# A change to a kernel

A Trainium2 kernel in raw Bass. Each change is traced through the code before it is run; then its result is given, and at the end why.

## The inputs

From the reference program:

~~~python
kernel_name = 'mk_seq_postln_d4_jaxref_r8_7db9e2'
~~~

The reference program's inputs, by name, type and shape:

~~~text
L0_attn_x: float32 [16, 256, 128]
L0_attn_wq_w: float32 [128, 128]
L0_attn_wq_b: float32 [128]
L0_attn_wk_w: float32 [128, 128]
L0_attn_wk_b: float32 [128]
L0_attn_wv_w: float32 [128, 128]
L0_attn_wv_b: float32 [128]
L0_attn_wo_w: float32 [128, 128]
L0_attn_wo_b: float32 [128]
L0_ffn_gate_w: float32 [128, 8]
L0_ffn_gate_b: float32 [8]
L0_ffn_w1: float32 [8, 128, 512]
L0_ffn_b1: float32 [8, 512]
L0_ffn_w2: float32 [8, 512, 128]
L0_ffn_b2: float32 [8, 128]
L1_attn_W_q: float32 [128, 128]
L1_attn_W_dkv: float32 [128, 32]
L1_attn_W_uk: float32 [32, 128]
L1_attn_W_uv: float32 [32, 128]
L1_attn_W_o: float32 [128, 128]
L1_attn_ln_gamma: float32 [32]
L1_attn_ln_beta: float32 [32]
L1_ffn_W_r: float32 [128, 128]
L1_ffn_W_k: float32 [128, 128]
L1_ffn_W_v: float32 [128, 128]
L1_ffn_mu_r: float32 [128]
L1_ffn_mu_k: float32 [128]
L2_attn_bv_q: float32 [16, 8]
L2_attn_bv_k: float32 [16, 8]
L2_attn_bv_v: float32 [16, 8]
L2_ffn_Wg: float32 [128, 8]
L2_ffn_W1: float32 [8, 128, 256]
L2_ffn_b1: float32 [8, 256]
L2_ffn_W2: float32 [8, 256, 128]
L2_ffn_b2: float32 [8, 128]
L3_attn_w_qkv: float32 [384, 128]
L3_attn_b_qkv: float32 [384]
L3_attn_w_o: float32 [128, 128]
L3_attn_b_o: float32 [128]
L3_ffn_W1: float32 [128, 512]
L3_ffn_b1: float32 [512]
L3_ffn_W2: float32 [512, 128]
L3_ffn_b2: float32 [128]
~~~

## The kernel

This version passes the check below. Parts that the changes do not touch are left out, as marked.

~~~python
from contextlib import ExitStack
import numpy as np
import concourse.bass as bass
from concourse import mybir
F32 = mybir.dt.float32
F32R = mybir.dt.float32r
BF16 = mybir.dt.bfloat16
ALU = mybir.AluOpType
ACT = mybir.ActivationFunctionType
AX = mybir.AxisListType
P = 128
B = 16
T = 2
L = T * P
NH = 16
HD = P // NH
G = 4
ROWS = P // G
MAX_HI = 3 * HD
MAX_LO = MAX_HI + 1
LAT = 32
NE = 8
EPS = 1e-5
MASKED = -1e30
class Event:
    def __init__(self, sem, per, base):
        self.sem, self.per, self.base = sem, per, base
    def at(self, seq, n=None):
        return seq * self.per + (self.base + (self.per if n is None else n))
# ... lines 30 to 42 left out
        act.wait_ge(e["xt_ps"].sem, count)
    act.copy(c.xin[:, par], c.X[:, s]).then_inc(e["xin"].sem, 1)
class Core:
# ... lines 46 to 48 left out
        sb = self.sb
        self.made = self.sem("constants_made")
        self.X = sb("X", [P, B, T, P])
        self.ident = sb("ident", [P, P])
        self.ident_r = sb("ident_r", [P, P], F32R)
        self.ident_b = sb("ident_b", [P, P], BF16)
        self.mask_f = sb("mask_f", [P, 2, P])
# ... lines 56 to 62 left out
        self.A = ctx.enter_context(nc.psum_tensor("A", [P, 2, 512], F32))
        self.S = ctx.enter_context(nc.psum_tensor("S", [P, 2, 2, 512], F32))
        self.O = ctx.enter_context(nc.psum_tensor("O", [P, 2, 512], F32))
        self.xin = sb("xin", [P, 2, T, P])
        self.xT = sb("xT", [P, L])
        self.xres = sb("xres", [P, T, P])
        self.res = sb("res", [P, T, P])
        self.stats = sb("stats", [P, T, 6])
        self.mv = sb("mv", [P, T, 2])
        self.ve = sb("ve", [P, T])
        self.rstd = sb("rstd", [P, T])
        self.trig = sb("trig", [P, 2, 2, L])
        self.t12 = sb("t12", [P, 2, 2, L])
        self.rot = sb("rot", [P, 2, L])
        self.hi = sb("hi", [P, 2, L], F32R)
        self.lo = sb("lo", [P, 2, L], F32R)
        self.QS = sb("QS", [P, 2, G, L], F32R)
        self.KS = sb("KS", [P, 2, G, L], F32R)
# ... lines 81 to 85 left out
        self.OT = sb("OT", [P, G, L])
        self.rinv = sb("rinv", [P, T, G, G])
        self.ctx_sb = sb("ctx_sb", [P, T, P])
        self.ctxT = sb("ctxT", [P, L])
    def sb(self, name, shape, dt=F32):
        return self.ctx.enter_context(self.nc.sbuf_tensor(name, shape, dt))
    def sem(self, name):
        return self.ctx.enter_context(self.nc.semaphore(name))
    def events(self, **per):
        for k in per:
            if k not in self.signals:
                self.signals[k] = [self.sem(k), 0]
        out = {k: Event(*[self.signals[k][0], v, self.signals[k][1]]) for k, v in per.items()}
        for k, v in per.items():
            self.signals[k][1] += v * B
        return out
LN_EVENTS = dict(res=1, bn=2, mv=2, ve=1, rstd=1, x=2)
# ... lines 103 to 105 left out
            dve.wait_ge(e["res"].sem, e["res"].at(s))
        dve.bn_stats(c.stats[:, t, :], c.res[:, t, :]).then_inc(e["bn"].sem, 1)
# ... lines 108 to 110 left out
        dve.wait_ge(e["bn"].sem, count)
        dve.bn_aggr(c.mv[:, t, :], c.stats[:, t, :]).then_inc(e["mv"].sem, 1)
# ... lines 113 to 115 left out
    pool.wait_ge(e["mv"].sem, count)
    pool.tensor_tensor(c.ve[:], c.mv[:, :, 1], c.eps[:], ALU.add).then_inc(e["ve"].sem, 1)
    count = held(pool, e["ve"].at(s))
    pool.wait_ge(c.made, 1)
    pool.wait_ge(e["ve"].sem, count)
    pool.tensor_tensor(c.rstd[:], c.ve[:], c.minus_half[:], ALU.pow).then_inc(e["rstd"].sem, 1)
def norm_write(c, e, dve, s):
    dve.wait_ge(e["rstd"].sem, e["rstd"].at(s))
# ... lines 124 to 127 left out
    def __init__(self, c, name, kind, layer, w):
        self.c, self.kind, self.layer, self.w = c, kind, layer, w
        ev = dict(xin=1, xt_ps=1, xt=1, v_ps=1, v=T, hi=1, lo=1, qst_ps=1, qs=1, kst_ps=1, ks=1,
                  p2=6, probs=6, pv=2, ot=2, ctx_ps=1, ctx=2, out_ps=1, xres=1, **LN_EVENTS)
        if kind == "sigmoid":
            ev.update(rot=2, add=1)
        else:
            ev.update(proj_ps=2, t12=4, rot=1, p1=6, rmax=6, mhi=1, m=1, mx_ps=2, qm=2,
                      rinv=2, ctxt_ps=1, ctxt=1)
        if kind == "latent":
            ev.update(lat_ps=1, lbn=T, lmv=T, lve=1, lrstd=1, lnorm=T, lscale=T, lat=T, latt_ps=1, latt=1)
        self.e = c.events(**ev)
        self.rest = None
        self.v_bank = c.O[:, 0] if kind == "latent" else c.A[:, 1]
        self.scale = HD ** -0.5 if kind != "sigmoid" else 2 * HD ** -0.5
# ... lines 143 to 148 left out
                pool.wait_ge(e["xt_ps"].sem, count)
# ... lines 150 to 154 left out
            pool.tensor_copy(c.xin[:, par], c.X[:, s]).then_inc(e["xin"].sem, 1)
# ... lines 156 to 159 left out
                pool.wait_ge(e["res"].sem, count)
# ... lines 161 to 163 left out
                pool.tensor_copy(c.xres[:], c.X[:, s]).then_inc(e["xres"].sem, 1)
# ... lines 165 to 189 left out
        c, e, w, kind = self.c, self.e, self.w, self.kind
        soft = kind != "sigmoid"
        def x_transposes(s, par):
            pe.wait_ge(e["xin"].sem, e["xin"].at(s))
# ... lines 194 to 197 left out
            mm.then_inc(e["xt_ps"].sem, 1)
        def latent(s, par):
            pe.wait_ge(e["xt"].sem, e["xt"].at(s))
# ... lines 201 to 212 left out
            pe.wait_ge(e["xt"].sem, e["xt"].at(s))
# ... lines 214 to 232 left out
                pe.wait_ge(e["xt"].sem, e["xt"].at(s))
# ... lines 234 to 244 left out
                pe.wait_ge(e["hi"].sem, e["hi"].at(s))
                pe.wait_ge(e["lo"].sem, e["lo"].at(s))
                if soft:
                    pe.wait_ge(e["t12"].sem, e["t12"].at(s))
                else:
                    pe.wait_ge(e["xt"].sem, e["xt"].at(s))
# ... lines 251 to 321 left out
        def weighted(s, par, pr, has_front=True):
# ... lines 323 to 333 left out
                    pe.wait_ge(e["res"].sem, e["res"].at(s - 1))
# ... lines 335 to 345 left out
        def out_transposes(s, has_front, last=False):
# ... lines 347 to 350 left out
                    pe.wait_ge(e["xt"].sem, e["xt"].at(s + 2))
# ... lines 352 to 364 left out
        def output(s, par, last=False):
# ... lines 366 to 500 left out
        c, e, w, kind = self.c, self.e, self.w, self.kind
        soft = kind != "sigmoid"
        def x_copy(s):
            act.wait_ge(e["xt_ps"].sem, e["xt_ps"].at(s))
# ... lines 505 to 509 left out
                    act.wait_ge(e["rot"].sem, e["rot"].at(s - 1))
            act.copy(c.xT[:], c.A[:, 0, 0:L]).then_inc(e["xt"].sem, 1)
# ... lines 512 to 517 left out
            act.wait_ge(e["rot"].sem, e["rot"].at(s))
            if begun(s - 1):
                act.wait_ge(e["kst_ps"].sem, e["kst_ps"].at(s - 1))
            act.copy(c.hi[:], c.rot[:]).then_inc(e["hi"].sem, 1)
# ... lines 522 to 605 left out
        c, e, w, kind = self.c, self.e, self.w, self.kind
# ... lines 607 to 631 left out
                dve.wait_ge(e["xin"].sem, e["xin"].at(s))
# ... lines 633 to 652 left out
                    dve.wait_ge(e["rot"].sem, e["rot"].at(s - 1))
# ... lines 654 to 658 left out
                                                 ALU.add, ALU.mult).then_inc(e["t12"].sem, 1)
                dve.wait_ge(e["t12"].sem, e["t12"].at(s))
                if begun(s - 1):
                    dve.wait_ge(e["lo"].sem, e["lo"].at(s - 1))
                if begun(s - 1):
                    dve.wait_ge(e["hi"].sem, e["hi"].at(s - 1))
                dve.tensor_tensor(c.rot[:], c.t12[:, 0], c.t12[:, 1], ALU.add).then_inc(e["rot"].sem, 1)
            else:
                dve.wait_ge(e["xt"].sem, e["xt"].at(s))
                if begun(s - 1):
                    dve.wait_ge(e["lo"].sem, e["lo"].at(s - 1))
                if begun(s - 1):
                    dve.wait_ge(e["hi"].sem, e["hi"].at(s - 1))
                for j in range(2):
                    dve.tensor_scalar(c.rot[:, j, :], c.xT[:], w["sqk"][:, j:j + 1], None,
                                      ALU.mult).then_inc(e["rot"].sem, 1)
        def round_lo(s):
            dve.wait_ge(e["hi"].sem, e["hi"].at(s))
# ... lines 677 to 679 left out
                dve.wait_ge(e["rot"].sem, e["rot"].at(s))
            dve.tensor_tensor(c.lo[:], c.rot[:], c.hi[:].bitcast(F32), ALU.subtract).then_inc(e["lo"].sem, 1)
# ... lines 682 to 734 left out
                    dve.wait_ge(e["add"].sem, e["add"].at(s - 1))
# ... lines 736 to 746 left out
            dve.wait_ge(e["xres"].sem, e["xres"].at(s))
# ... lines 748 to 751 left out
                dve.tensor_tensor(c.res[:], out, c.xres[:], ALU.add).then_inc(e["res"].sem, 1)
# ... lines 753 to 755 left out
                   .then_inc(e["add"].sem, 1)
                dve.wait_ge(e["add"].sem, e["add"].at(s))
                dve.tensor_tensor(c.res[:], c.ctxT[:].rearrange("p (t d) -> p t d", t=T), c.xres[:], ALU.add)\
                   .then_inc(e["res"].sem, 1)
# ... lines 760 to 832 left out
    def __init__(self, c, name, w):
        self.c, self.w = c, w
        self.e = c.events(zero=1, xin=1, xt_ps=1, xt=1, mixed=2, xk=1, xr=1, k_ps=1, relu=1, act=1,
                          r_ps=1, v_ps=1, gate=1, gated=1, xres=1, **LN_EVENTS)
# ... lines 837 to 840 left out
    def pool(self, pool):
        c, e = self.c, self.e
        def tail(s, par):
            if begun(s - 1):
                count = held(pool, e["res"].at(s - 1))
                pool.wait_ge(c.made, 1)
                pool.wait_ge(e["res"].sem, count)
            pool.tensor_copy(c.xres[:], c.X[:, s]).then_inc(e["xres"].sem, 1)
            norm_rstd(c, e, pool, s)
        def step(k, par, has_tail, has_front):
            if has_tail:
                tail(k - 1, 1 - par)
        pipeline(pool, lambda s, par: None, step, tail)
# ... lines 854 to 856 left out
            pe.wait_ge(e["xin"].sem, e["xin"].at(s))
            if begun(s - 2):
                pe.wait_ge(e["xt"].sem, e["xt"].at(s - 2))
# ... lines 860 to 969 left out
    def __init__(self, c, name, w):
        self.c, self.w = c, w
        self.e = c.events(xin=1, xt_ps=1, xt=1, q_ps=1, q=1, kv_ps=1, kv=T, g_ps=1, g=1,
                          o_ps=1, o=1, out_ps=1, xres=1, **LN_EVENTS)
    banks = ChannelMix.banks
    def pool(self, pool):
        c, e, w = self.c, self.e, self.w
        def tail(s, par):
            if begun(s - 1):
                count = held(pool, e["res"].at(s - 1))
                pool.wait_ge(c.made, 1)
                pool.wait_ge(e["res"].sem, count)
            pool.tensor_tensor(c.xres[:], c.X[:, s], w["bo"][:].unsqueeze(1).broadcast_to((P, T, P)), ALU.add).then_inc(e["xres"].sem, 1)
            norm_rstd(c, e, pool, s)
        def step(k, par, has_tail, has_front):
            if has_tail:
                tail(k - 1, 1 - par)
        pipeline(pool, lambda s, par: None, step, tail)
# ... lines 988 to 1020 left out
        def output(s, par):
            b = self.banks(par)
            pe.wait_ge(e["o"].sem, e["o"].at(s))
            for t in range(T):
                mm = pe.matmul(b[2][:, t * P:(t + 1) * P], w["oT"][:, t * P:(t + 1) * P], w["wo"][:], start=True, stop=True)
            mm.then_inc(e["out_ps"].sem, 1)
# ... lines 1027 to 1108 left out
class Mlp:
    def __init__(self, c, name, w, out):
        self.c, self.w, self.out = c, w, out
        self.e = c.events(xin=1, xt_ps=1, xt=1, h_ps=2, ha=2, hd=2, y_ps=1, xres=1, stored=16, **LN_EVENTS)
    banks = ChannelMix.banks
    def pool(self, pool):
        c, e, w = self.c, self.e, self.w
        def tail(s, par):
            if begun(s - 1):
                count = held(pool, e["res"].at(s - 1))
                pool.wait_ge(c.made, 1)
                pool.wait_ge(e["res"].sem, count)
            pool.tensor_tensor(c.xres[:], c.X[:, s], w["b2"][:].unsqueeze(1).broadcast_to((P, T, P)), ALU.add).then_inc(e["xres"].sem, 1)
            norm_rstd(c, e, pool, s)
        def step(k, par, has_tail, has_front):
            if has_tail:
                tail(k - 1, 1 - par)
        pipeline(pool, lambda s, par: None, step, tail)
    def sync(self, sp):
        c, e = self.c, self.e
        with sp.Fori(0, B) as s:
            sp.wait_ge(e["x"].sem, e["x"].at(s))
            sp.dma_start(self.out[s].rearrange("(t p) d -> p t d", t=T), c.X[:, s]).then_inc(e["stored"].sem, 16)
        sp.wait_ge(e["stored"].sem, e["stored"].at(B - 1))
# ... lines 1133 to 1172 left out
    def act(self, act):
# ... lines 1174 to 1182 left out
        def middle(s, par):
# ... lines 1184 to 1186 left out
            for j in range(2):
                act.activation(w["h"][:, par, j], self.banks(par)[2][:, j * L:(j + 1) * L], ACT.Relu,
                               bias=w["b1"][:, j:j + 1]).then_inc(e["ha"].sem, 1)
# ... lines 1190 to 1224 left out
class Experts:
    def __init__(self, c, name, layer, w):
# ... lines 1227 to 1231 left out
        self.e = c.events(xin=1, xt_ps=1, xt=1, lg_ps=1, d=1, ex=1, gate=self.NG, sc=1, z=T, z_ps=1, zT=1,
                          wt_ps=1, wt=1, b_ps=1, acc0=1, zhi=1, zlo=1, h_ps=NE, ha=NE * self.NA, hd=NE * self.ND,
                          y_ps=NE, acc=NE - 1, xres=1, **LN_EVENTS)
        c, hidden = self.c, w["hidden"]
# ... lines 1236 to 1282 left out
    def pe(self, pe):
        c, e, w, NJ = self.c, self.e, self.w, self.NJ
# ... lines 1285 to 1317 left out
        def hidden(s, par, x):
# ... lines 1319 to 1332 left out
            for j in range(NJ):
                bank, col = self.place(j)
                out, chunk = c.S[:, x % 2, bank, col:col + L], slice(j * P, (j + 1) * P)
# ... lines 1336 to 1339 left out
        def output(s, x):
            pe.wait_ge(e["ha"].sem, e["ha"].at(s, (x + 1) * self.NA))
            if self.ND:
                pe.wait_ge(e["hd"].sem, e["hd"].at(s, (x + 1) * self.ND))
            if x >= 2:
                pe.wait_ge(e["acc"].sem, e["acc"].at(s, x - 1))
            else:
                added = e["acc"] if x == 0 else e["res"]
                if begun(s - 1):
                    pe.wait_ge(added.sem, added.at(s - 1))
            for t in range(T):
                for j in range(NJ):
                    mm = pe.matmul(c.O[:, x % 2, t * P:(t + 1) * P], w["h"][:, x % 2, j, t * P:(t + 1) * P],
                                   w["w2"][:, x * NJ + j], start=j == 0, stop=j == NJ - 1)
            mm.then_inc(e["y_ps"].sem, 1)
# ... lines 1355 to 1370 left out
    def act(self, act):
# ... lines 1372 to 1401 left out
        def relu(s, x):
            act.wait_ge(e["h_ps"].sem, e["h_ps"].at(s, x + 1))
            if x >= 2:
                act.wait_ge(e["y_ps"].sem, e["y_ps"].at(s, x - 1))
            else:
                if begun(s - 1):
                    act.wait_ge(e["y_ps"].sem, e["y_ps"].at(s - 1, NE + x - 1))
            for j in range(self.NA):
                bank, col = self.place(j)
                act.activation(w["h"][:, x % 2, j], c.S[:, x % 2, bank, col:col + L], ACT.Relu,
                               bias=w["b1"][:, x * self.NJ + j:x * self.NJ + j + 1]).then_inc(e["ha"].sem, 1)
# ... lines 1413 to 1421 left out
    def dve(self, dve):
        c, e, w, NJ = self.c, self.e, self.w, self.NJ
        def bc(col):
            return col.unsqueeze(2).broadcast_to((P, T, NE))
        def gate(s, par, part):
            n = (0, 2, 5, 9, 13, 17)[part]
            def link(ins):
                nonlocal n
                n += 1
                ins.then_inc(e["gate"].sem, 1)
                count = held(dve, e["gate"].at(s, n))
                dve.wait_ge(c.made, 1)
                dve.wait_ge(e["gate"].sem, count)
            if part == 0:
                dve.wait_ge(e["lg_ps"].sem, e["lg_ps"].at(s))
                lg = c.A[:, 1, 0:T * NE].rearrange("p (t x) -> p t x", x=NE)
# ... lines 1438 to 1458 left out
        def blend_one(s, par, part, link):
            v1, v2, i1, i2 = picks()
# ... lines 1461 to 1480 left out
        def blend_two(s, par, part, link):
            v1, v2, i1, i2 = picks()
            iota = w["iota"][:].unsqueeze(1).broadcast_to((P, T, NE))
# ... lines 1484 to 1493 left out
            else:
                sc_free(s)
                dve.tensor_tensor(w["sc"][:, par], w["oh"][:, 4], bc(w["g"][:, 1]), ALU.mult).then_inc(e["sc"].sem, 1)
        def sc_free(s):
            if begun(s - 2):
                dve.wait_ge(e["wt_ps"].sem, e["wt_ps"].at(s - 2))
            if begun(s - 2):
                dve.wait_ge(e["res"].sem, e["res"].at(s - 2))
        def start_sum(s):
            dve.wait_ge(e["b_ps"].sem, e["b_ps"].at(s))
            dve.wait_ge(e["xres"].sem, e["xres"].at(s))
            dve.tensor_tensor(w["acc0"][:].rearrange("p t d -> p (t d)"), c.A[:, 1, 0:L],
                              c.xres[:].rearrange("p t d -> p (t d)"), ALU.add).then_inc(e["acc0"].sem, 1)
        def relu(s, x):
            dve.wait_ge(e["h_ps"].sem, e["h_ps"].at(s, x + 1))
            if x >= 2:
                dve.wait_ge(e["y_ps"].sem, e["y_ps"].at(s, x - 1))
            else:
                if begun(s - 1):
                    dve.wait_ge(e["y_ps"].sem, e["y_ps"].at(s - 1, NE + x - 1))
            for j in range(self.NA, NJ):
                bank, col = self.place(j)
                dve.tensor_scalar(w["h"][:, x % 2, j], c.S[:, x % 2, bank, col:col + L], w["b1"][:, x * NJ + j:x * NJ + j + 1],
                                  0.0, ALU.add, ALU.max).then_inc(e["hd"].sem, 1)
        def add(s, par, x):
            dve.wait_ge(e["y_ps"].sem, e["y_ps"].at(s, x + 1))
# ... lines 1520 to 1529 left out
            for t in range(T):
                ins = dve.scalar_tensor_tensor(dst[:, t, :], c.O[:, x % 2, t * P:(t + 1) * P], w["sc"][:, par, t, x:x + 1],
                                               src[:, t, :], ALU.mult, ALU.add)
            ins.then_inc((e["res"] if x == NE - 1 else e["acc"]).sem, 1)
        def low(s, par):
            dve.wait_ge(e["zhi"].sem, e["zhi"].at(s))
            if begun(s - 2):
                dve.wait_ge(e["h_ps"].sem, e["h_ps"].at(s - 2))
# ... lines 1538 to 1544 left out
        def step(k, par, has_tail, has_front):
            for x in range(NE):
# ... lines 1547 to 1550 left out
                if x > 0:
                    add(k, par, x - 1)
                if has_front and x == 6:
                    gate(k + 1, 1 - par, 5)
                if has_front and x == 7:
                    low(k + 1, 1 - par)
                if x == 1 and has_tail:
                    norm_write(c, e, dve, k - 1)
            add(k, par, NE - 1)
            norm_stats(c, e, dve, k)
# ... lines 1561 to 1566 stand in the diff
        sb = c.sb
        loads = {n: [] for n in ("consts", "l0", "x0", "x", "moe0", "l1", "l2", "moe2", "l3")}
        def load(group, dst, src):
            loads[group].append((dst, src))
            return dst
        def row(name):
            return d[name].rearrange("(o n) -> o n", o=1).broadcast_to((P, d[name].shape[0]))
        raw_spread = c.probs[:, 0:2].rearrange("p n b g l -> p (n b g l)")[:, 0:4 * G * P]
        load("consts", c.ident[:], d["ident"])
# ... lines 1576 to 1582 left out
        def carve(shapes, at=0):
            got = {}
            for name, shape in shapes.items():
                size = int(np.prod(shape))
                axes = " ".join("abc"[:len(shape)])
                view = work[:, at:at + size]
                got[name] = view.rearrange(f"p ({axes}) -> p {axes}", **dict(zip("abc", shape)))
                at += size
            assert at <= 6 * 2 * G * P
            return got
        w0 = dict(wqk_both=sb("wqk0", [P, 2, 2, P]), wv=sb("wv0", [P, P]), wo=sb("wo0", [P, P]),
# ... lines 1594 to 1599 left out
        w1 = dict(wq=sb("wq1", [P, 2, P]), uk=sb("uk1", [LAT, 2, P]), uv=sb("uv1", [LAT, P]),
# ... lines 1601 to 1616 left out
        w2 = dict(raw_qk=sb("raw_qk", [P, 2]), raw_v=sb("raw_v", [P, P]), sqk=sb("sqk", [P, 2]),
# ... lines 1618 to 1620 left out
        moe = {}
        for layer, hidden in ((0, d["w1_0"].shape[2]), (2, d["w1_2"].shape[2])):
            nj = hidden // P
            moe[layer] = m = dict(
                hidden=hidden, w1=sb(f"ew1_{layer}", [P, NE, hidden]), w2=sb(f"ew2_{layer}", [P, NE * nj, P]),
                b1=sb(f"eb1_{layer}", [P, NE * nj]), b2=sb(f"eb2_{layer}", [NE, P]), gate=sb(f"eg_{layer}", [P, NE]),
                bg=sb(f"ebg_{layer}", [P, NE]))
            load(f"moe{layer}", m["w1"][:], d[f"w1_{layer}"])
            load(f"moe{layer}", m["w2"][:], d[f"w2_{layer}"])
            load(f"moe{layer}", m["b1"][:], d[f"b1_{layer}"])
# ... lines 1631 to 1637 stand in the diff
                      top=sb("top", [P, T]), total=sb("total", [P, T]), inv=sb("inv", [P, T]), g=sb("g", [P, 8, T]),
                      wT=sb("wT", [NE, L]))
        for m in moe.values():
# ... lines 1641 to 1646 stand in the diff
        for dst, name in ((w3["wq"], "wq3"), (w3["wkv"], "wkv3"), (w3["wo"], "wo3"), (w3["bq"], "bq3"), (w3["blocks"], "blocks")):
            load("l3", dst[:], d[name])
        load("l3", w3["bkv"][:], row("bkv3"))
        load("l3", w3["bo"][:], row("bo3"))
        w4 = dict(w1=sb("w1_3", [P, 4 * P]), w2=sb("w2_3", [P, 4, P]), b1=sb("b1_3", [P, 4]), b2=sb("b2_3", [P, P]),
                             xT=w3["xT"], h=shared["h"])
        for dst, name in ((w4["w1"], "w1_3"), (w4["w2"], "w2_3"), (w4["b1"], "b1_3")):
            load("l3", dst[:], d[name])
        load("l3", w4["b2"][:], row("b2_3"))
# ... lines 1656 to 1666 stand in the diff
            eng.wait_ge(loaded[group], 16 * len(loads[group]))
            if n == 0:
                eng.wait_ge(loaded["x0"], 16 * len(loads["x0"]))
                eng.wait_ge(loaded["consts"], 16 * len(loads["consts"]))
                eng.wait_ge(made, N_MADE)
            else:
                eng.wait_ge(phases[n - 1][1].e["x"].sem, phases[n - 1][1].e["x"].at(done))
            return phase
        block = ctx.enter_context(nc.Block())
        @block.sync
        def _(sp):
# ... lines 1678 to 1688 stand in the diff
                enter(pe, n).pe(pe)
# ... lines 1690 to 1696 stand in the diff
        @block.vector
        def _(dve):
            dve.memset(c.V[:], 0.0).then_inc(made, 1)
            dve.memset(c.M[:].bitcast(F32), 0.0).then_inc(made, 1)
            dve.memset(c.ones[:], 1.0).then_inc(made, 1)
            dve.memset(c.eps[:], EPS).then_inc(made, 1)
            dve.memset(c.minus_half[:], -0.5).then_inc(made, 1)
            dve.memset(w1["bqk"][:], 0.0).then_inc(made, 1)
# ... lines 1705 to 1718 stand in the diff
                    dve.tensor_scalar(wm["nu"][:], wm["mu"][:], -1.0, 1.0, ALU.mult, ALU.add).then_inc(signs, 1)
                    dve.wait_ge(loaded["l2"], 16 * len(loads["l2"]))
                    dve.tensor_scalar(w2["neg_qk"][:], w2["raw_qk"][:], 0.0, None, ALU.is_lt).then_inc(signs, 1)
                    dve.tensor_scalar(w2["neg_v"][:], w2["raw_v"][:], 0.0, 0.5, ALU.is_lt, ALU.mult).then_inc(signs, 1)
                    dve.tensor_scalar(w2["sv"][:], w2["raw_v"][:], 0.0, 0.5, ALU.is_gt, ALU.mult).then_inc(signs, 1)
                    dve.wait_ge(signs, 4)
                    dve.scalar_tensor_tensor(w2["sqk"][:], w2["raw_qk"][:], 0.0, w2["neg_qk"][:], ALU.is_gt, ALU.subtract)\
                       .then_inc(signs, 1)
                    dve.tensor_tensor(w2["sv"][:], w2["sv"][:], w2["neg_v"][:], ALU.subtract).then_inc(signs, 1)
                    dve.wait_ge(signs, 6)
                phase.dve(dve)
def shape_constants():
    f = np.float32
    rows = np.arange(P)
# ... lines 1733 to 1743 left out
    half = HD // 2
# ... lines 1745 to 1757 left out
def layout(inputs):
# ... lines 1759 to 1776 left out
    for layer, pre, names in ((0, "L0_ffn_", ("gate_w", "w1", "b1", "w2", "b2")), (2, "L2_ffn_", ("Wg", "W1", "b1", "W2", "b2"))):
        gate, w1, b1, w2, b2 = (a[pre + n] for n in names)
# ... lines 1779 to 1803 left out
~~~

## The check

Each version is built for the chip and then run in the instruction-level simulator with its race detector on. The run must end, and the outputs must be finite and agree with the reference within bounds. A version can fail by a data race, a semaphore race, a deadlock, NaN or inf, wrong values, a read of memory that it has not written, or a refusal by the build. The simulator fills memory that was never written with NaN and refuses most reads of bytes that still belong to an earlier tile.

## Change 1, to the kernel above

~~~diff
--- before.py
+++ after.py
@@ -1561,6 +1561,329 @@
             if has_front:
                 start_sum(k + 1)
         pipeline(dve, front, step, lambda s, par: norm_write(c, e, dve, s))
+class Routed:
+    SLOTS = 256
+    def __init__(self, c, name, layer, w):
+        self.c, self.layer, self.w = c, layer, w
+        self.K = 1 if layer == 0 else 2
+        self.hidden = w["hidden"]
+        self.NJ = self.hidden // P
+        self.NA = self.NJ // 2
+        self.NT = (self.K * B * L + NE * (self.SLOTS - 1)) // self.SLOTS
+        self.e = c.events(**{"res": 1, "bn": 2, "mv": 2, "ve": 4, "rstd": 4, "nmr": 4, "x": 2})
+        names = ("xt_ps", "xt", "lg", "gate", "ex", "rank_ps", "za", "zd", "scat", "tx_ps", "hi", "lo", "whi", "wlo",
+                 "w2c", "h_ps", "ha", "hd", "y_ps", "yg", "in0", "in1", "out0", "out1", "got0", "got1", "got2", "got3")
+        self.s = {n: c.sem(f"{name}_{n}") for n in names}
+        nc = c.nc
+        self.rows = nc.dram_tensor(f"{name}_rows", [self.NT * self.SLOTS, P], F32, kind="Internal").ap()
+        self.made = nc.dram_tensor(f"{name}_made", [self.NT * self.SLOTS, P], F32, kind="Internal").ap()
+        self.LOGITS, self.WEIGHT, self.CHOSEN, self.SLOT, self.TILES = 3, 26, 24, 41, 44
+    def pool(self, pool):
+        c, s, w, e = self.c, self.s, self.w, self.e
+        n2 = self.NJ * P
+        def fetch(j):
+            par = j % 2
+            x = pool.value_load(w["te"][0:1, j:j + 1], min_val=0, max_val=NE - 1)
+            if j >= 2:
+                pool.wait_ge(s["y_ps"], j - 1)
+                pool.wait_ge(s["ha"], (j - 1) * self.NA)
+                pool.wait_ge(s["hd"], (j - 1) * self.NA)
+                pool.wait_ge(s["yg"], j - 1)
+            pool.tensor_copy(w["b1c"][:, par, 0:self.NJ], w["b1x"][:, x, :]).then_inc(s["w2c"], 1)
+            pool.tensor_copy(w["w2c"][:, par, 0:n2], w["w2x"][:, x, :]).then_inc(s["w2c"], 1)
+            pool.tensor_copy(w["b2c"][:, par], w["b2x"][:, x, :]).then_inc(s["w2c"], 1)
+        pool.wait_ge(s["gate"], self.SLOT)
+        for n in range(B * T):
+            q, t = n // T, n % T
+            if q < w["z_act"]:
+                pool.wait_ge(s["za"], n + 1)
+            else:
+                pool.wait_ge(s["zd"], q - w["z_act"] + 1)
+            pool.indirect_dma_start(self.rows, bass.IndirectOffsetOnAxis(w["sli"][:, n:n + 1], 0), w["z"][:, q, t, :],
+                                    None).then_inc(s["scat"], 16)
+        pool.wait_ge(s["gate"], self.TILES)
+        for j in range(self.NT):
+            fetch(j)
+        pool.wait_ge(s["out0"], 16 * ((self.NT + 1) // 2))
+        pool.wait_ge(s["out1"], 16 * (self.NT // 2))
+        def gather(q):
+            if q >= 4:
+                pool.wait_ge(e["res"].sem, e["res"].at(q - 4))
+            for t in range(T):
+                pool.indirect_dma_start(w["yt"][:, q % 4, t, :], None, self.made,
+                                        bass.IndirectOffsetOnAxis(w["sli"][:, 2 * q + t:2 * q + t + 1], 0))\
+                    .then_inc(s[f"got{q % 4}"], 16)
+        def scales(g):
+            at = slice(8 * g, 8 * g + 8)
+            pool.wait_ge(e["mv"].sem, e["mv"].at(4 * g + 3))
+            pool.tensor_tensor(w["ves"][:, at], w["mvs"][:, at, 1], w["epss"][:], ALU.add).then_inc(e["ve"].sem, 2)
+            pool.tensor_tensor(w["minus"][:, at], w["zeros"][:, 0:8], w["mvs"][:, at, 0], ALU.subtract).then_inc(e["ve"].sem, 2)
+            pool.wait_ge(e["ve"].sem, e["ve"].at(4 * g))
+            pool.tensor_tensor(w["rstds"][:, at], w["ves"][:, at], w["halves"][:], ALU.pow).then_inc(e["rstd"].sem, 4)
+            pool.wait_ge(e["rstd"].sem, e["rstd"].at(4 * g))
+            pool.tensor_tensor(w["nmr"][:, at], w["minus"][:, at], w["rstds"][:, at], ALU.mult).then_inc(e["nmr"].sem, 4)
+        for q in range(4):
+            gather(q)
+        for g in range(4):
+            for q in range(4 * g + 4, min(4 * g + 8, B)):
+                gather(q)
+            scales(g)
+    def sync(self, sp):
+        s, w = self.s, self.w
+        def load(j):
+            if j >= 2:
+                sp.wait_ge(s["tx_ps"], j - 1)
+            sp.dma_start(self.c.xin[:, j % 2], self.rows[j * self.SLOTS:(j + 1) * self.SLOTS].rearrange("(t p) d -> p t d", t=T))\
+              .then_inc(s[f"in{j % 2}"], 16)
+        def store(j):
+            sp.wait_ge(s["yg"], j + 1)
+            sp.dma_start(self.made[j * self.SLOTS:(j + 1) * self.SLOTS].rearrange("(t p) d -> p t d", t=T), w["yg"][j % 2])\
+              .then_inc(s[f"out{j % 2}"], 16)
+        sp.wait_ge(s["scat"], 16 * B * T)
+        for j in range(self.NT):
+            load(j)
+            if j >= 2:
+                store(j - 2)
+        store(self.NT - 2)
+        store(self.NT - 1)
+    def pe(self, pe):
+        c, s, w, NJ, NA = self.c, self.s, self.w, self.NJ, self.NA
+        def transposes(q):
+            if q >= 2:
+                pe.wait_ge(s["xt"], q - 1)
+            for t in range(T):
+                mm = pe.transpose(c.S[:, q % 2, 0, t * P:(t + 1) * P], c.X[:, q, t, :], c.ident[:])
+            mm.then_inc(s["xt_ps"], 1)
+        def logits(q):
+            pe.wait_ge(s["xt"], q + 1)
+            for t in range(T):
+                n = 2 * q + t
+                mm = pe.matmul(c.A[:, 1, n * NE:(n + 1) * NE], c.rot[:, q % 2, t * P:(t + 1) * P], w["gate"][:],
+                               start=True, stop=True)
+            mm.then_inc(s["lg"], 1)
+        for q in range(B):
+            transposes(q)
+            if q > 0:
+                logits(q - 1)
+        logits(B - 1)
+        pe.wait_ge(s["gate"], self.CHOSEN)
+        pe.matmul(c.O[:, 0, 0:B * T * NE], w["earlier"][:], w["ohb"][:], start=True, stop=True)
+        pe.matmul(c.O[:, 1, 0:B * T * NE], w["ones_b"][:], w["ohb"][:], start=True, stop=True).then_inc(s["rank_ps"], 1)
+        def tile_transposes(j):
+            pe.wait_ge(s[f"in{j % 2}"], 16 * (j // 2 + 1))
+            if j >= 2:
+                pe.wait_ge(s["hi"], j - 1)
+                pe.wait_ge(s["lo"], j - 1)
+            for t in range(T):
+                mm = pe.transpose(c.A[:, j % 2, t * P:(t + 1) * P], c.xin[:, j % 2, t, :], c.ident[:])
+            mm.then_inc(s["tx_ps"], 1)
+        def hidden(j):
+            par = j % 2
+            pe.wait_ge(s["lo"], j + 1)
+            pe.wait_ge(s["wlo"], j + 1)
+            if j >= 2:
+                pe.wait_ge(s["ha"], (j - 1) * NA)
+                pe.wait_ge(s["hd"], (j - 1) * NA)
+            for n in range(NJ):
+                half, col = n // NA, (n % NA) * L
+                out, chunk = c.S[:, par, half, col:col + L], slice(n * P, (n + 1) * P)
+                pe.matmul(out, w["whi"][par][:, chunk], c.hi[:, par], start=True, stop=False)
+                pe.matmul(out, w["whi"][par][:, chunk], c.lo[:, par], start=False, stop=False)
+                mm = pe.matmul(out, w["wlo"][par][:, chunk], c.hi[:, par], start=False, stop=True)
+                if n % NA == NA - 1:
+                    mm.then_inc(s["h_ps"], 1)
+        def output(j):
+            par = j % 2
+            pe.wait_ge(s["ha"], (j + 1) * NA)
+            pe.wait_ge(s["hd"], (j + 1) * NA)
+            pe.wait_ge(s["w2c"], 3 * j + 3)
+            if j >= 2:
+                pe.wait_ge(s["yg"], j - 1)
+            for t in range(T):
+                for n in range(NJ):
+                    mm = pe.matmul(c.O[:, par, t * P:(t + 1) * P], w["h"][:, par, n, t * P:(t + 1) * P],
+                                   w["w2c"][:, par, n * P:(n + 1) * P], start=n == 0, stop=n == NJ - 1)
+            mm.then_inc(s["y_ps"], 1)
+        tile_transposes(0)
+        for j in range(self.NT):
+            hidden(j)
+            if j + 1 < self.NT:
+                tile_transposes(j + 1)
+            if j > 0:
+                output(j - 1)
+        output(self.NT - 1)
+    def act(self, act):
+        c, s, w, e, NJ, NA = self.c, self.s, self.w, self.e, self.NJ, self.NA
+        for q in range(B):
+            act.wait_ge(s["xt_ps"], q + 1)
+            if q >= 2:
+                act.wait_ge(s["lg"], q - 1)
+            act.copy(c.rot[:, q % 2], c.S[:, q % 2, 0, 0:L]).then_inc(s["xt"], 1)
+        act.wait_ge(s["gate"], self.LOGITS)
+        act.activation(w["EX"], w["LG"], ACT.Exp).then_inc(s["ex"], 1)
+        if self.layer == 0:
+            act.wait_ge(s["gate"], self.WEIGHT)
+            for n in range(2 * w["z_act"]):
+                act.activation(w["z"][:, n // T, n % T, :], c.X[:, n // T, n % T, :], ACT.Copy, scale=w["wt"][:, n:n + 1])\
+                   .then_inc(s["za"], 1)
+        def weights_hi(j):
+            x = act.value_load(w["te"][0:1, j:j + 1], min_val=0, max_val=NE - 1)
+            if j >= 2:
+                act.wait_ge(s["h_ps"], 2 * (j - 1))
+                act.wait_ge(s["wlo"], j - 1)
+            act.copy(w["whi"][j % 2], w["w1"][:, x, :]).then_inc(s["whi"], 1)
+        def rows_hi(j):
+            act.wait_ge(s["tx_ps"], j + 1)
+            if j >= 2:
+                act.wait_ge(s["h_ps"], 2 * (j - 1))
+                act.wait_ge(s["lo"], j - 1)
+            act.copy(c.hi[:, j % 2], c.A[:, j % 2, 0:L]).then_inc(s["hi"], 1)
+        def relu(j):
+            par = j % 2
+            act.wait_ge(s["h_ps"], 2 * j + 1)
+            act.wait_ge(s["w2c"], 3 * j + 1)
+            if j >= 2:
+                act.wait_ge(s["y_ps"], j - 1)
+            for n in range(NA):
+                act.activation(w["h"][:, par, n], c.S[:, par, 0, n * L:(n + 1) * L], ACT.Relu, bias=w["b1c"][:, par, n:n + 1])\
+                   .then_inc(s["ha"], 1)
+        act.wait_ge(s["gate"], self.TILES)
+        weights_hi(0)
+        rows_hi(0)
+        for j in range(self.NT):
+            if j + 1 < self.NT:
+                weights_hi(j + 1)
+                rows_hi(j + 1)
+            relu(j)
+        for q in range(B):
+            act.wait_ge(e["nmr"].sem, e["nmr"].at(q))
+            for t in range(T):
+                n = 2 * q + t
+                act.activation(c.X[:, q, t, :], c.X[:, q, t, :], ACT.Identity, bias=w["nmr"][:, n:n + 1],
+                               scale=w["rstds"][:, n:n + 1]).then_inc(e["x"].sem, 1)
+    def dve(self, dve):
+        c, s, w, e, NJ, NA = self.c, self.s, self.w, self.e, self.NJ, self.NA
+        N = B * T
+        n = 0
+        def link(ins):
+            nonlocal n
+            n += 1
+            ins.then_inc(s["gate"], 1)
+            dve.wait_ge(s["gate"], n)
+        def by_token(col):
+            return col.unsqueeze(2).broadcast_to((P, N, NE))
+        def by_expert(r):
+            return r.unsqueeze(1).broadcast_to((P, N, NE))
+        LG, EX, PR, T1, OH1, OH2, C = (w[k][:, :, :] for k in ("LG", "EX", "PR", "T1", "OH1", "OH2", "C"))
+        tok = w["tok"]
+        mx, total, inv, v1, m1, v2, m2, last = (tok[:, k] for k in range(8))
+        dve.wait_ge(s["lg"], B)
+        link(dve.tensor_tensor(LG, c.A[:, 1, 0:N * NE].rearrange("p (j x) -> p j x", x=NE), by_expert(w["bg"][:]), ALU.add))
+        link(dve.tensor_reduce(mx, LG, AX.X, ALU.max, negate=True))
+        link(dve.tensor_tensor(LG, LG, by_token(mx), ALU.add))
+        dve.wait_ge(s["ex"], 1)
+        link(dve.tensor_reduce(total, EX, AX.X, ALU.add))
+        link(dve.reciprocal(inv, total))
+        link(dve.tensor_tensor(PR, EX, by_token(inv), ALU.mult))
+        link(dve.tensor_reduce(v1, PR, AX.X, ALU.max))
+        link(dve.tensor_tensor(T1, PR, by_token(v1), ALU.is_equal))
+        link(dve.tensor_tensor(T1, T1, by_expert(w["down"][:]), ALU.mult))
+        link(dve.tensor_reduce(m1, T1, AX.X, ALU.max))
+        link(dve.tensor_tensor(OH1, by_expert(w["down"][:]), by_token(m1), ALU.is_equal))
+        link(dve.scalar_tensor_tensor(C, OH1, -2.0, PR, ALU.mult, ALU.add))
+        link(dve.tensor_reduce(v2, C, AX.X, ALU.max))
+        link(dve.tensor_tensor(T1, C, by_token(v2), ALU.is_equal))
+        link(dve.tensor_tensor(T1, T1, by_expert(w["down"][:]), ALU.mult))
+        link(dve.tensor_reduce(m2, T1, AX.X, ALU.max))
+        link(dve.tensor_tensor(OH2, by_expert(w["down"][:]), by_token(m2), ALU.is_equal))
+        link(dve.tensor_tensor(T1, OH1, OH2, ALU.add))
+        link(dve.tensor_tensor(C, T1, PR, ALU.mult))
+        link(dve.scalar_tensor_tensor(T1, C, 0.0, by_expert(w["up"][:]), ALU.is_gt, ALU.mult))
+        link(dve.tensor_reduce(last, T1, AX.X, ALU.max))
+        link(dve.tensor_tensor(OH1, by_expert(w["up"][:]), by_token(last), ALU.is_equal))
+        link(dve.tensor_tensor(T1, C, OH1, ALU.mult))
+        link(dve.tensor_copy(w["ohb"][:].rearrange("p (j x) -> p j x", x=NE), OH1))
+        assert n == self.CHOSEN
+        link(dve.tensor_reduce(w["wt"][:], T1, AX.X, ALU.add))
+        link(dve.memset(tok[:, 0], 0.0))
+        assert n == self.WEIGHT
+        counts, full, ends, starts, shift = (w["per"][:, k] for k in range(5))
+        totals, upto = w["totals"], w["upto"]
+        dve.wait_ge(s["rank_ps"], 1)
+        link(dve.tensor_copy(totals.rearrange("p (x j) -> p x j", x=NE), c.O[:, 1, 0:N * NE].rearrange("p (j x) -> p x j", x=NE)))
+        link(dve.tensor_tensor_scan(upto, totals, totals, 0.0, ALU.add, ALU.max))
+        by_x = totals.rearrange("p (x j) -> p x j", x=NE)
+        link(dve.tensor_reduce(counts, by_x, AX.X, ALU.add))
+        link(dve.tensor_tensor(w["over"][:], counts.unsqueeze(2).broadcast_to((P, NE, 16)),
+                               w["steps"][:].unsqueeze(1).broadcast_to((P, NE, 16)), ALU.is_gt))
+        link(dve.tensor_reduce(full, w["over"][:], AX.X, ALU.add))
+        link(dve.tensor_tensor_scan(ends, full, full, 0.0, ALU.add, ALU.max))
+        link(dve.tensor_tensor(starts, ends, full, ALU.subtract))
+        link(dve.tensor_tensor(shift, upto.rearrange("p (x j) -> p x j", x=NE)[:, :, N - 1], counts, ALU.subtract))
+        link(dve.scalar_tensor_tensor(shift, starts, float(self.SLOTS), shift, ALU.mult, ALU.subtract))
+        link(dve.tensor_tensor(upto, upto, totals, ALU.subtract))
+        link(dve.tensor_tensor(upto.rearrange("p (x j) -> p x j", x=NE), upto.rearrange("p (x j) -> p x j", x=NE),
+                               shift.unsqueeze(2).broadcast_to((P, NE, N)), ALU.add))
+        link(dve.tensor_tensor(T1, c.O[:, 0, 0:N * NE].rearrange("p (j x) -> p j x", x=NE),
+                               upto.rearrange("p (x j) -> p j x", x=NE), ALU.add))
+        link(dve.tensor_tensor(T1, T1, OH1, ALU.mult))
+        link(dve.tensor_reduce(mx, T1, AX.X, ALU.add))
+        link(dve.tensor_copy(w["sli"][:], mx))
+        assert n == self.SLOT
+        link(dve.tensor_tensor(w["past"][:, 0:self.NT], w["tiles"][:, 0:self.NT].unsqueeze(2).broadcast_to((P, self.NT, NE)),
+                               ends.unsqueeze(1).broadcast_to((P, self.NT, NE)), ALU.is_ge))
+        link(dve.tensor_reduce(w["tef"][:, 0:self.NT], w["past"][:, 0:self.NT], AX.X, ALU.add))
+        link(dve.tensor_scalar(w["te"][:, 0:self.NT], w["tef"][:, 0:self.NT], float(NE - 1), None, ALU.min))
+        assert n == self.TILES
+        for q in range(w["z_act"], B):
+            dve.tensor_tensor(w["z"][:, q], c.X[:, q], w["wt"][:, 2 * q:2 * q + 2].unsqueeze(2).broadcast_to((P, T, P)),
+                              ALU.mult).then_inc(s["zd"], 1)
+        def weights_lo(j):
+            x = dve.value_load(w["te"][0:1, j:j + 1], min_val=0, max_val=NE - 1)
+            dve.wait_ge(s["whi"], j + 1)
+            if j >= 2:
+                dve.wait_ge(s["h_ps"], 2 * (j - 1))
+            dve.tensor_tensor(w["wlo"][j % 2], w["w1"][:, x, :], w["whi"][j % 2].bitcast(F32), ALU.subtract).then_inc(s["wlo"], 1)
+        def rows_lo(j):
+            dve.wait_ge(s["hi"], j + 1)
+            if j >= 2:
+                dve.wait_ge(s["h_ps"], 2 * (j - 1))
+            dve.tensor_tensor(c.lo[:, j % 2], c.A[:, j % 2, 0:L], c.hi[:, j % 2].bitcast(F32), ALU.subtract).then_inc(s["lo"], 1)
+        def relu(j):
+            par = j % 2
+            dve.wait_ge(s["h_ps"], 2 * j + 2)
+            dve.wait_ge(s["w2c"], 3 * j + 1)
+            if j >= 2:
+                dve.wait_ge(s["y_ps"], j - 1)
+            for k in range(NA):
+                dve.tensor_scalar(w["h"][:, par, NA + k], c.S[:, par, 1, k * L:(k + 1) * L], w["b1c"][:, par, NA + k:NA + k + 1],
+                                  0.0, ALU.add, ALU.max).then_inc(s["hd"], 1)
+        def finish(j):
+            dve.wait_ge(s["y_ps"], j + 1)
+            dve.wait_ge(s["w2c"], 3 * j + 3)
+            if j >= 2:
+                dve.wait_ge(s[f"out{j % 2}"], 16 * (j // 2))
+            dve.tensor_tensor(w["yg"][j % 2], c.O[:, j % 2, 0:L].rearrange("p (t d) -> p t d", t=T),
+                              w["b2c"][:, j % 2].unsqueeze(1).broadcast_to((P, T, P)), ALU.add).then_inc(s["yg"], 1)
+        weights_lo(0)
+        rows_lo(0)
+        for j in range(self.NT):
+            if j + 1 < self.NT:
+                weights_lo(j + 1)
+                rows_lo(j + 1)
+            relu(j)
+            if j > 0:
+                finish(j - 1)
+        finish(self.NT - 1)
+        for q in range(B):
+            dve.wait_ge(s[f"got{q % 4}"], 32 * (q // 4 + 1))
+            dve.tensor_tensor(c.X[:, q], c.X[:, q], w["yt"][:, q % 4], ALU.add).then_inc(e["res"].sem, 1)
+            for t in range(T):
+                dve.wait_ge(e["res"].sem, e["res"].at(q))
+                dve.bn_stats(w["stat"][:, 2 * q + t, :], c.X[:, q, t, :]).then_inc(e["bn"].sem, 1)
+            for t in range(T):
+                dve.wait_ge(e["bn"].sem, e["bn"].at(q, t + 1))
+                dve.bn_aggr(w["mvs"][:, 2 * q + t, :], w["stat"][:, 2 * q + t, :]).then_inc(e["mv"].sem, 1)
 def build(nc, x, out, d):
     with ExitStack() as ctx:
         c = Core(nc, ctx)
@@ -1631,7 +1954,7 @@
             load(f"moe{layer}", m["b2"][:], d[f"b2_{layer}"])
             load(f"moe{layer}", m["gate"][:], d[f"gate_{layer}"])
         load("moe0", moe[0]["bg"][:], row("bg_0"))
-        shared = dict(iota=sb("iota", [P, NE]), w1_lo=sb("ew1_lo", [P, NE * d["w1_0"].shape[2]], F32R),
+        shared = dict(iota=sb("iota", [P, NE]), w1_lo=sb("ew1_lo", [P, NE * d["w1_2"].shape[2]], F32R),
                       **carve(dict(h=(2, 4, L), zT=(2, L), z=(T, P), acc0=(T, P), acc=(T, P))), lg=sb("lg", [P, T, NE]), d=sb("d", [P, T, NE]),
                       ex=sb("ex", [P, T, NE]), pr=sb("pr", [P, T, NE]), v8=sb("v8", [P, T, NE]), f8=sb("f8", [P, T, NE]),
                       i8=sb("i8", [P, T, NE], mybir.dt.uint32), sc=sb("sc", [P, 2, T, NE]), oh=sb("oh", [P, 5, T, NE]),
@@ -1641,6 +1964,29 @@
             for k, v in shared.items():
                 m[k] = v
         load("consts", shared["iota"][:], row("iota"))
+        m0 = moe[0]
+        nj0 = m0["hidden"] // P
+        nt0 = (B * L + NE * 255) // 256
+        routed = dict(
+            hidden=m0["hidden"], w1=m0["w1"], gate=m0["gate"], bg=m0["bg"], z_act=10,
+            b1x=m0["b1"][:].rearrange("p (x n) -> p x n", n=nj0),
+            w2x=m0["w2"][:].rearrange("p (x n) d -> p x (n d)", n=nj0), b2x=sb("b2x", [P, NE, P]),
+            **carve(dict(z=(B, T, P), h=(2, 4, L))), yt=c.OT[:].rearrange("p g (t d) -> p g t d", t=T),
+            yg=[c.ctx_sb[:], c.ctxT[:].rearrange("p (t d) -> p t d", t=T)],
+            whi=[c.QS[:, k].rearrange("p g l -> p (g l)")[:, 0:m0["hidden"]] for k in range(2)],
+            wlo=[c.KS[:, k].rearrange("p g l -> p (g l)")[:, 0:m0["hidden"]] for k in range(2)],
+            w2c=c.t12[:].rearrange("p s j l -> p s (j l)"), b1c=sb("b1c", [P, 2, nj0]), b2c=sb("b2c", [P, 2, P]),
+            ohb=sb("ohb", [P, B * T * NE], BF16), tok=sb("tok", [P, 8, B * T]), wt=sb("wt", [P, B * T]),
+            sli=sb("sli", [P, B * T], mybir.dt.uint32), totals=c.xres[:].rearrange("p t d -> p (t d)"), upto=c.res[:].rearrange("p t d -> p (t d)"),
+            per=sb("per", [P, 5, NE]), over=sb("over", [P, NE, 16]), steps=sb("steps", [P, 16]), tiles=sb("tiles", [P, 40]),
+            past=sb("past", [P, 40, NE]), tef=sb("tef", [P, 40]), te=sb("te", [P, 40], mybir.dt.int32),
+            down=sb("down", [P, NE]), up=sb("up", [P, NE]), earlier=sb("earlier", [P, P], BF16), ones_b=sb("ones_b", [P, P], BF16),
+            mvs=sb("mvs", [P, B * T, 2]), stat=sb("stat", [P, B * T, 6]), ves=sb("ves", [P, B * T]), minus=sb("minus", [P, B * T]),
+            rstds=sb("rstds", [P, B * T]), nmr=sb("nmr", [P, B * T]), epss=sb("epss", [P, 8]), halves=sb("halves", [P, 8]),
+            zeros=sb("zeros", [P, P]), **{k: sb(f"route_{k}", [P, B * T, NE]) for k in ("T1", "OH1", "OH2")},
+            **{k: c.OT[:, i].rearrange("p (n x) -> p n x", x=NE) for i, k in enumerate(("LG", "EX", "PR", "C"))})
+        load("moe0", routed["b2x"][:].rearrange("p x n -> p (x n)"),
+             d["b2_0"].rearrange("(o x) n -> o (x n)", o=1).broadcast_to((P, NE * P)))
         w3 = dict(wq=sb("wq3", [P, P]), wkv=sb("wkv3", [P, 2 * P]), wo=sb("wo3", [P, P]), bq=sb("bq3", [P, 1]),
                              bkv=sb("bkv3", [P, 2 * P]), bo=sb("bo3", [P, P]), blocks=sb("blocks", [P, P]),
                              **carve(dict(xT=(2, L), q=(2, L), kv=(2, T, 2 * P), g=(P,), oT=(L,)), at=8 * L))
@@ -1656,11 +2002,12 @@
         loaded = {g: c.sem(f"loaded_{g}") for g in loads}
         made = c.made
         signs = c.sem("signs")
-        phases = [("l0", Attention(c, "rope0", "rope", 0, w0)), ("moe0", Experts(c, "moe0", 0, moe[0])),
+        phases = [("l0", Attention(c, "rope0", "rope", 0, w0)), ("moe0", Routed(c, "moe0", 0, routed)),
                   ("l1", Attention(c, "latent1", "latent", 1, w1)), ("l1", ChannelMix(c, "mix1", wm)),
                   ("l2", Attention(c, "sigmoid2", "sigmoid", None, w2)), ("moe2", Experts(c, "moe2", 2, moe[2])),
                   ("l3", LinearAttention(c, "linear3", w3)), ("l3", Mlp(c, "mlp3", w4, out))]
-        N_MADE = 13
+        N_MADE = 27
+        zeroed = c.sem("rows_zeroed")
         phases[0][1].rest = loaded["x"], 16 * len(loads["x"])
         def enter(eng, n, done=B - 1):
             group, phase = phases[n]
@@ -1678,11 +2025,19 @@
             for group in ("consts", "l0", "x0", "x", "moe0", "l1", "l2", "moe2", "l3"):
                 for dst, src in loads[group]:
                     sp.dma_start(dst, src).then_inc(loaded[group], 16)
+            rows = phases[1][1].rows
+            sp.wait_ge(made, N_MADE)
+            sp.dma_start(rows.rearrange("(n p) d -> p n d", p=P),
+                         routed["zeros"][:].unsqueeze(1).broadcast_to((P, rows.shape[0] // P, P))).then_inc(zeroed, 16)
+            phases[1][1].sync(sp)
             phases[-1][1].sync(sp)
         @block.gpsimd
         def _(pool):
             for n in range(len(phases)):
-                enter(pool, n, B - 2).pool(pool)
+                phase = enter(pool, n, B - 2)
+                if n == 1:
+                    pool.wait_ge(zeroed, 16)
+                phase.pool(pool)
         @block.tensor
         def _(pe):
             for n in range(len(phases)):
@@ -1690,7 +2045,7 @@
         @block.scalar
         def _(act):
             for n in range(len(phases)):
-                if n in (1, 5):
+                if n == 5:
                     group, phase = phases[n]
                     phase.split_hi(act, phases[n - 1][1].e, loaded[group], 16 * len(loads[group]))
                 enter(act, n, B - 2).act(act)
@@ -1705,14 +2060,27 @@
             dve.memset(moe[2]["bg"][:], 0.0).then_inc(made, 1)
             dve.wait_ge(made, 1)
             dve.memset(c.V[:, :, :, :, HD:HD + 1].rearrange("p a t h o -> p (a t h) o"), 1.0).then_inc(made, 1)
+            dve.memset(routed["epss"][:], EPS).then_inc(made, 1)
+            dve.memset(routed["halves"][:], -0.5).then_inc(made, 1)
+            dve.memset(routed["zeros"][:], 0.0).then_inc(made, 1)
+            dve.memset(routed["ones_b"][:], 1.0).then_inc(made, 1)
             dve.wait_ge(loaded["consts"], 16 * len(loads["consts"]))
+            for k in range(5):
+                dve.tensor_scalar(routed["tiles"][:, 8 * k:8 * k + 8], shared["iota"][:], 1.0, 8.0 * k, ALU.mult, ALU.add)\
+                   .then_inc(made, 1)
+            for k in range(2):
+                dve.tensor_scalar(routed["steps"][:, 8 * k:8 * k + 8], shared["iota"][:], 256.0, 2048.0 * k, ALU.mult, ALU.add)\
+                   .then_inc(made, 1)
+            dve.tensor_scalar(routed["down"][:], shared["iota"][:], -1.0, 8.0, ALU.mult, ALU.add).then_inc(made, 1)
+            dve.tensor_scalar(routed["up"][:], shared["iota"][:], 1.0, 1.0, ALU.mult, ALU.add).then_inc(made, 1)
+            dve.tensor_scalar(routed["earlier"][:], c.mask_f[:, 0], 0.0, None, ALU.is_lt).then_inc(made, 1)
             dve.tensor_copy(c.ident_r[:], c.ident[:]).then_inc(made, 1)
             dve.tensor_copy(c.ident_b[:], c.ident[:]).then_inc(made, 1)
             dve.tensor_copy(c.mask_q[:], c.mask_f[:, 0]).then_inc(made, 1)
             dve.tensor_copy(c.mask_k[:], c.mask_f[:, 1]).then_inc(made, 1)
             dve.tensor_copy(c.spread[:].rearrange("p a g l -> p (a g l)"), raw_spread).then_inc(made, 1)
             for n in range(len(phases)):
-                if n in (1, 5):
+                if n == 5:
                     phases[n][1].split_lo(dve)
                 phase = enter(dve, n)
                 if n == 2:
~~~

### Trace

1. Hunks, in diff order.
 - New class `Routed`: DRAM `rows` and `made`; private semaphores; event counts `res=1, bn=2, mv=2, ve=4, rstd=4, nmr=4, x=2`; PSUM A, S and O; buffers `xin, rot, hi, lo, QS, KS, t12, OT, ctx_sb, ctxT, xres, res`.
 - `w1_lo` is resized to the hidden size of layer 2.
 - The `routed` dict adds carves, new SBUF tensors and the `b2x` load.
 - `phases[1]` becomes `Routed`; `N_MADE = 27`; semaphore `rows_zeroed` is added.
 - SP zeroes `rows` by DMA, then runs `Routed.sync`. Pool waits `zeroed` at n == 1.
 - `split_hi` and `split_lo` run for n == 5 only.
 - DVE makes more constants, with 14 more `made` increments.

2. Constants. The new `made` increments are `epss, halves, zeros, ones_b` (4), `tiles` (5), `steps` (2), and `down, up, earlier` (3). That is 14, and 13 + 14 = 27. `tiles`, `steps` and the rest read `iota` and `mask_f` after the wait on `loaded["consts"]`. The count matches.

3. Sizes. `NT = (1*16*256 + 8*255)//256 = 6136//256 = 23`, so `rows` has 5888 rows, or 46 blocks of 128. The carve takes z = 16*2*128 = 4096 and h = 2*4*256 = 2048, together 6144. The assert allows 6*2*4*128 = 6144, so it holds exactly. `w2c` on `t12` has 512 columns per parity and `h` has 4 chunks, which fit NJ up to 4. With NA = NJ//2 at most 2, each S half takes at most 512 fp32, one bank. Total SBUF space cannot be formed from the printed lines.

4. Zeroing. Does a scatter land before the zero DMA? SP waits `made` 27 and issues the DMA with `zeroed` += 16, and Pool holds on `pool.wait_ge(zeroed, 16)` before its first scatter. By the Trainium skill's DMA page, the full 16 means that all the data has landed. Ordered.

5. Front of `Routed` on PE, ACT and DVE. PE enters after `x.at(15)`. `transposes(0)` and `(1)` write S banks 0 and 2 of the four; `transposes(2)` waits `xt` >= 1. ACT copies S to `rot`, and from q = 2 waits `lg` >= q-1. DVE reads A bank 1 only after `lg` >= 16, when PE has finished all its logits. The rank matmuls wait `gate` >= 24, after `ohb` is copied; DVE reads O after `rank_ps` >= 1. No two engines meet in a bank here.

6. Gate counts. Three links end at the shifted LG, and `LOGITS = 3` releases the `Exp`. The next 21 links end at `ohb`: 24 = CHOSEN. Two more give 26. From `totals` through `sli` there are 15 links, giving 41 = SLOT, then 3 give 44 = TILES. The asserts hold, and each link waits for its own completion, which covers same-engine reads.

7. Tile loop. `in0`/`in1` alternate, and `load(j)` waits `tx_ps` >= j-1, itself behind the earlier load's 16, so no two loads share a semaphore in flight. ACT and DVE both read A bank j%2, but `rows_lo(j)` waits `hi` >= j+1, which orders them. S half 0 is read by ACT and half 1 by DVE, in different banks; PE rewrites them at j+2 only after `ha` and `hd` reach (j+1)*NA. At j = 2, `fetch(2)` waits `y_ps` 1, `ha` and `hd` NA, and `yg` 1, all produced by tile 0, whose `w2c` reached 3. At j = 22, the last, `finish(22)` waits `out0` >= 176 = 11 stores (0, 2, ..., 20), all issued by then. Pool later waits `out0` >= 192 (12 stores) and `out1` >= 176 (11 stores). These counts are reachable.

8. Gather. q = 0 to 3 use `got0`..`got3`, two DMAs of 16 each, and DVE waits 32. `gather(4)` waits `res.at(0)`, after DVE has read `yt` slot 0. `yt` lies over LG, EX, PR and C in `OT`, whose last readers precede `gate` 44. In order.

9. Scales. Do the event counts match the increments? `at(seq)` gives seq*per + base + per. For `ve`, per = 4, and base = 16 from the 16 sequences of phase 0 at 1 each. One `scales(g)` issues two instructions with += 2, so 4 per group.
 - g = 0: `mv.at(3)` is 8 above base and DVE supplies it. `ve` reaches base+4, and the wait `ve.at(0)` = base+4 passes. `rstd` += 4 meets `rstd.at(0)` = base+4. `nmr` reaches 4.
 - g = 1: `gather(8)` to `gather(11)` wait `res.at(4)` to `res.at(7)`. DVE supplies these from `got` alone. `mv.at(7)` passes too. The two additions bring `ve` to base+8. The wait is `e["ve"].at(4)` = 4*4 + base + 4 = base+20.

10. Could something else raise `ve` by 12? In this phase the only lines that increment it are those two of `scales`, on Pool. The `norm_rstd` of later phases also runs on Pool, behind this wait, and phase 0's contribution is already inside base. Even all four groups would give base+16, below 20. So Pool stops for ever in g = 1.

11. ACT by the same arithmetic: `e["nmr"].at(q)` is 4q+4. q = 0 needs 4 and passes; q = 1 needs 8, but `nmr` holds 4. ACT stops after two `x` increments. Every engine's entry to phase 2 waits `x.at(14)` or `x.at(15)`, so none can enter. The final SP loop waits on the last `x` and also hangs.

12. Other places. `w1_lo` serves only layer 2 now that `split_hi` and `split_lo` skip n == 1. GpSimd's compute operands are all SBUF. `OH1` feeds `ohb` as exact 0/1 in BF16. The register loads of `te` follow `gate` >= 44 on Pool and ACT, and the link wait on DVE.

13. Weighing. No race or refusal shows in the printed lines before the tail of `Routed`. The count mismatch in step 9 is met on every schedule: `ve` holds base+8 against a wait for base+20. The forecast is a hang in phase 1.

Verdict before the run: it deadlocks (chance of passing: 3 in 100).

### Result

The version deadlocked.

~~~text
DeadlockException: Deadlock detected!
simulate(): machine quiescent with 29 timeline(s) still parked — deadlock:
  core 0 I-1411: parked on SemWait { wait: SyncWait { sync_type: semaphore, id: 133, ant_name: Some("ve"), wait_mode: sem_ge_imm, wait_value: Some(36), wait_reg: None }, receive_overhead_ns: 8 }
  core 0 I-16362: parked on SemWait { wait: SyncWait { sync_type: semaphore, id: 148, ant_name: Some("nmr"), wait_mode: sem_ge_imm, wait_value: Some(8), wait_reg: None }, receive_overhead_ns: 8 }
  core 0 I-20841: parked on SemWait { wait: SyncWait { sync_type: semaphore, id: 173, ant_name: Some("moe0_got0"), wait_mode: sem_ge_imm, wait_value: Some(128), wait_reg: None }, receive_overhead_ns: 7 }
[cut]
~~~

## Trying a fix

Steps 9 to 11 found this: `ve` is parked at wait_value 36, which is base 16 + 20, and `nmr` at 8, which is `nmr.at(1)`. The `got0` wait for 128 is DVE at q = 12, whose gather lies behind the stalled Pool. The list is cut. `rstd` shares the slip; the repair must make rates, waits and later bases agree.

~~~diff
--- before.py
+++ after.py
@@ -1571,5 +1571,5 @@
         self.NA = self.NJ // 2
         self.NT = (self.K * B * L + NE * (self.SLOTS - 1)) // self.SLOTS
-        self.e = c.events(**{"res": 1, "bn": 2, "mv": 2, "ve": 4, "rstd": 4, "nmr": 4, "x": 2})
+        self.e = c.events(**{"res": 1, "bn": 2, "mv": 2, "ve": 1, "rstd": 1, "nmr": 1, "x": 2})
         names = ("xt_ps", "xt", "lg", "gate", "ex", "rank_ps", "za", "zd", "scat", "tx_ps", "hi", "lo", "whi", "wlo",
                  "w2c", "h_ps", "ha", "hd", "y_ps", "yg", "in0", "in1", "out0", "out1", "got0", "got1", "got2", "got3")
@@ -1619,7 +1619,7 @@
             pool.tensor_tensor(w["ves"][:, at], w["mvs"][:, at, 1], w["epss"][:], ALU.add).then_inc(e["ve"].sem, 2)
             pool.tensor_tensor(w["minus"][:, at], w["zeros"][:, 0:8], w["mvs"][:, at, 0], ALU.subtract).then_inc(e["ve"].sem, 2)
-            pool.wait_ge(e["ve"].sem, e["ve"].at(4 * g))
+            pool.wait_ge(e["ve"].sem, e["ve"].at(4 * g + 3))
             pool.tensor_tensor(w["rstds"][:, at], w["ves"][:, at], w["halves"][:], ALU.pow).then_inc(e["rstd"].sem, 4)
-            pool.wait_ge(e["rstd"].sem, e["rstd"].at(4 * g))
+            pool.wait_ge(e["rstd"].sem, e["rstd"].at(4 * g + 3))
             pool.tensor_tensor(w["nmr"][:, at], w["minus"][:, at], w["rstds"][:, at], ALU.mult).then_inc(e["nmr"].sem, 4)
         for q in range(4):
~~~

Each group adds 4 to `ve`, `rstd` and `nmr`, and the Pool waits become base + 4g + 4. ACT needs q + 1 of `nmr`, supplied by its own group. The phase adds 16 to each, as `events` books for later bases. No space or instruction is added. The remaining risk is a race or wrong values in the tail of `Routed`, or in the phases after it, which the hang had hidden. Chance of passing: 83 in 100.

The patched version passed the check.

The run confirms that Pool gets past `scales(1)` and that every later phase ends with right values. It did not run on a chip. The patch cures the fault: each wait still demands every increment of its batch. It adds no instruction and no order that the change did not ask for, and gives up no part of the change. The two wait edits were not tested apart from the counts, and the printed code shows no further place to mend.

## Why change 1 failed

The deciding rule is arithmetic in the code: `Event.at` multiplies `seq` by `per`, so for an event that is waited for at a `seq` above 0, or on the base that a later phase takes, `per` must equal the increments per sequence, averaged over a batch where one batch serves several sequences, and a wait must be reachable by its increments. Before the change, `norm_rstd` added one per sequence under the 1 of `LN_EVENTS`. A chip would hang too (not run), since no instruction supplies the missing counts; the Trainium skill's page on debugging hangs lists unsatisfiable semaphore waits as a cause.

The edit of the `ve` wait keeps what that wait covers: with `per` 1, `at(4 * g)` would be base + 4g + 1, which the first of the two `ve` additions of 2 could meet alone, so the wait would no longer cover the write of `minus`, which the `nmr` multiply reads. Whether that would fail the check was not run. The edit of the `rstd` wait changes only the number: one instruction adds all 4, so base + 4g + 1 and base + 4g + 4 wait for the same instruction.

The trace in hindsight. The forecast was right. Step 9 decided it, step 10 ruled out any other source of increments, and step 11 gave the `nmr` wait exactly. Step 3 left the SBUF total open because lines were left out; the simulation ran, so the build had space. The pass of the patched version settles in the simulator, not on a chip, the orderings in steps 4 to 8 and the reachable store counts 192 and 176. The trace named no second fault, and none showed.

To carry over. When a per-sequence event counter is fed by batched instructions, compute total increments against `at()` for the second batch as well as the first, because the first can pass by coincidence. After changing `per`, check that the wait still demands every increment of its batch.
